# A change to a kernel

A Trainium2 kernel in raw Bass. Each change is traced through the code before it is run; then its result is given, and at the end why.

## The inputs

The reference program's inputs, by name, type and shape:

~~~text
x: float32 [4, 512, 512]
ctx_2048: float32 [4, 512, 512]
g_xattn: float32 [2]
g_ffn: float32 [2]
L0_xattn_Wi: float32 [1536, 16]
L0_xattn_bi: float32 [16]
L0_xattn_Wf: float32 [1536, 16]
L0_xattn_bf: float32 [16]
L0_xattn_ln_scale: float32 [512]
L0_ffn_gate_cp: float32 [8134]
L0_ffn_up_cp: float32 [8134]
L0_ffn_down_cp: float32 [8134]
L1_ffn_gate_w: float32 [2048, 512]
L1_ffn_up_w: float32 [2048, 512]
L1_ffn_down_w: float32 [512, 2048]
~~~

## The kernel

This version passes the check below. Parts that the changes do not touch are left out, as marked.

~~~python
from contextlib import ExitStack
import concourse.bass as bass
from concourse import mybir
import numpy as np
F32 = mybir.dt.float32
F16 = mybir.dt.float16
BF16 = mybir.dt.bfloat16
U32 = mybir.dt.uint32
U8 = mybir.dt.uint8
I32 = mybir.dt.int32
ALU = mybir.AluOpType
ACT = mybir.ActivationFunctionType
# ... lines 13 to 16 left out
B, S, D = 4, 512, 512
# ... lines 18 to 20 left out
NH, DH = 16, 32
HG = P // DH
VW = DH + 1
INTER = 2048
KI = INTER // P
def scoped(nc, used):
    def sem(name):
        used.append(nc.alloc_semaphore(name))
        return used[-1]
    return sem
class Tally:
    def __init__(self, eng, sem, it, per):
        self.eng, self.sem, self.it, self.per, self.n = eng, sem, it, per, 0
    def inc(self, ins):
        self.n += 1
        ins.then_inc(self.sem, 1)
    def wait(self):
        self.eng.wait_ge(self.sem, self.it * self.per + self.n)
# ... lines 39 to 60 left out
def mlstm_phase(nc, A, X, tg, CST, idf, idb, idh, spline, peaks, ROOM, used, stack):
# ... lines 62 to 65 left out
    sem = scoped(nc, used)
# ... lines 67 to 109 left out
    bias_loaded = sem("a_bias_loaded")
    consts_in, tanh_ready, eps_ready = sem("a_consts_in"), sem("a_tanh"), sem("a_eps")
    x_in, ctx_in, np_in = ([sem(f"a_{n}{b}") for b in range(B)] for n in ("x_in", "ctx_in", "np_in"))
    (w_loaded, pre_dve, pre_act, pre_pool, mv_ready, sd_ready, xn_ready, t_ready, t_taken, gates_ready,
     gates_taken, z_ready, az_ready, el_ready, v_ready, m_ready, p_ready, r_ready, uw_ready, tm_ready,
     tm_taken, dve_own) = (
        sem("a_" + n) for n in (
            "w_loaded", "pre_dve", "pre_act", "pre_pool", "mv", "sd", "xn", "t", "t_taken", "gates",
            "gates_taken", "z", "az", "el", "v", "m", "p", "r", "uw", "tm", "tm_taken", "dve_own"))
    (ctx_again, va_ready, ku_ready, out_ready, state_ready, state_taken, read_ready, read_taken, qk_ready, d_ready,
     c_ready, pv_done, o_taken, hc_ready, sq_ready, vr_ready, sv_ready, hv_ready, x_back, x_final, fin_own, ku_first, e_ready) = (
        sem("h_" + n) for n in (
# ... lines 122 to 131 left out
    with nc.Block() as block:
# ... lines 133 to 227 left out
        def _(act):
# ... lines 229 to 237 left out
            for b in range(B):
                if b >= 1 and b + 1 < B:
                    deviation(b + 1)
                for n in range(8 * b, 8 * b + 8):
                    act.wait_ge(t_ready, n + 1)
                    dst = (QT(b) if n % 8 < 4 else KT[:, b, :, :])[:, n % 4, :]
                    nc.scalar.copy(dst, ring[n % 6][:, :]).then_inc(t_taken, 1)
# ... lines 245 to 254 left out
            nc.scalar.copy(part(0), NM).then_inc(p_ready, 1)
# ... lines 256 to 259 left out
            for q in range(1, 3):
                act.wait_ge(r_ready, q)
                nc.scalar.copy(part(q), RR).then_inc(p_ready, 1)
# ... lines 263 to 272 left out
            def take_state(n):
# ... lines 274 to 276 left out
                for j in range(HG):
                    rows, cols = slice(DH * j, DH * j + DH), slice(VW * j, VW * j + VW)
                    ins = nc.scalar.activation(
                        SS[rows, n % 2, :, cols], T[0][rows, 0:STATES].rearrange("p (c f) -> p c f", c=NC - 1)[:, :, cols],
# ... lines 281 to 646 left out
SUB = 512
POLY = 4
# ... lines 649 to 657 left out
PIECES = 5
WINDOWS = PIECES - 1
WIDTH = 18
APART = 129
MOMS = PIECES * (POLY + 1)
N_RAW = WINDOWS * WIDTH
NF = N_RAW + MOMS
# ... lines 665 to 685 left out
def cubic(v0, s):
    return [[sum(BINOM[l][m] * v0 ** (l - m) * s ** m * BASIS[l, k] for l in range(m, 4)) for k in range(4)]
            for m in range(POLY)]
CT_HIGH, CT_LOW, CT_AGAIN, CT_ROWS = 0, 32, 64, 64 + PIECES * POLY
def stacked(select):
# ... lines 691 to 693 left out
    for at, part in ((CT_HIGH, high), (CT_LOW, high), (CT_AGAIN, low)):
        out[at:at + PIECES * POLY] = part
    return out
def class_constants():
    t, i = spline_grid()
    coefs = np.zeros((INTER, PIECES, POLY, 4))
    select = np.zeros((2, 2 * POLY + (PIECES - 2) * POLY, CLASSES, NF))
    second = np.zeros((NF, INTER), np.uint8)
    moments = np.zeros((D, CLASSES, 32))
    for c, (rows, knots, centre, regions, raw) in enumerate(row_classes()):
        at = slice(c * ROWS_C, (c + 1) * ROWS_C)
        phase = t[rows * D] - i[rows * D]
        for p in range(PIECES):
# ... lines 707 to 713 left out
            moments[a:e, c, p * (POLY + 1):(p + 1) * (POLY + 1)] = np.stack([*value[:3], high, value[3] - high], axis=1)
            for m in range(POLY + 1):
                select[0, p * POLY + min(m, POLY - 1), c, N_RAW + p * (POLY + 1) + m] = 4
        for f, (r, e) in enumerate(raw):
            if e >= D:
                continue
            for piece in range(2):
                p = r + piece
                select[piece, p * POLY:(p + 1) * POLY, c, f] = basis_values(e - centre[p])
            second[f, at] = e >= knots[:, r]
    coefs = coefs.reshape(INTER // P, P, PIECES, POLY, 4).transpose(1, 2, 0, 3, 4)
    moments = moments.reshape(KD, P, CLASSES * 32).transpose(1, 0, 2)
    index = ROW_ORDER.reshape(INTER // P, P).T
    return {"class_coefs": np.ascontiguousarray(coefs).astype(np.float32).reshape(P, -1),
            "class_select": stacked(select.transpose(1, 0, 2, 3).reshape(PIECES * POLY, -1)),
# ... lines 729 to 731 left out
def class_windows(cps):
    _, i = spline_grid()
    base = i.reshape(INTER, D)[ROW_ORDER, 0]
    at = np.clip(base[:, None] - 1 + np.arange(2 * POLY)[None, :], 0, N_CTRL - 1)
    w = np.stack([np.asarray(cp)[at] for cp in cps])
    return np.ascontiguousarray(w.reshape(2, INTER // P, P, 2 * POLY).transpose(2, 0, 1, 3))
# ... lines 738 to 766 left out
class SplineCoefficients:
    def __init__(self, nc, A, SCL, CO, scratch, stack):
# ... lines 769 to 772 left out
        self.CPW = sb("CPW", [P, 2, INTER // P, 2 * POLY])
        self.COEF = sb("COEF", [P, 2, 4, 4 * RC])
        self.CCOEF = sb("CCOEF", [P, PIECES, INTER // P, POLY, 4])
# ... lines 776 to 781 left out
        self.loaded, self.mx_ready, self.all_max, self.parts_ready, self.parts_stored, self.own = (
            nc.alloc_semaphore("k_" + n) for n in ("loaded", "mx", "all_max", "parts", "parts_stored", "own"))
    def load(self, sp):
# ... lines 785 to 788 left out
        sp.dma_start(self.CCOEF[:, :, :, :, :], self.A["class_coefs"].rearrange(
            "p (q n m k) -> p q n m k", q=PIECES, n=INTER // P, m=POLY)).then_inc(self.loaded, 16)
# ... lines 791 to 793 left out
            sp.dma_start(self.scratch[part].rearrange("a m (p c) -> p (a m) c", p=P),
                         self.PB[:, part, :, :, :].rearrange("p a m c -> p (a m) c")).then_inc(self.parts_stored, 16)
        sp.wait_ge(self.parts_stored, 48)
    def largest(self, pool):
        pool.wait_ge(self.mx_ready, 2)
        pool.partition_all_reduce(self.MXA[:, :], self.MX[:, :], P, RMAX).then_inc(self.all_max, 1)
    def vector_steps(self, v):
        WIN, CPW, COEF, CCOEF, TMP, CF, CO, PB, MX, MXA, SC, SCL = (
            self.WIN, self.CPW, self.COEF, self.CCOEF, self.TMP, self.CF, self.CO, self.PB, self.MX, self.MXA, self.SC, self.SCL)
        own, parts_ready = Tally(v, self.own, 0, 0), self.parts_ready
        def step(ins):
            own.inc(ins)
            own.wait()
        v.wait_ge(self.loaded, 64)
        v.tensor_reduce(MX[:, 0:2], CPW[:, :, :, :].rearrange("p t n q -> p t (n q)"), AX.X, ALU.max,
                        apply_absolute_value=True).then_inc(self.mx_ready, 1)
        v.tensor_reduce(MX[:, 2:3], WIN[:, :, :].rearrange("p k c -> p (k c)"), AX.X, ALU.max,
                        apply_absolute_value=True).then_inc(self.mx_ready, 1)
        for piece in range(2):
            step(v.tensor_tensor(TMP[:, :, :, :].rearrange("p m k c -> p m (k c)"),
                                 WIN[:, piece:piece + 4, :].rearrange("p k c -> p (k c)").unsqueeze(1).to_broadcast([P, 4, 4 * RC]),
                                 COEF[:, piece, :, :], ALU.mult))
            yield
            step(v.tensor_reduce(CF[:, piece, :, :], TMP[:, :, :, :].rearrange("p m k c -> p m c k"), AX.X, ALU.add))
            yield
        prod = TMP[:, :, :, :].rearrange("p m k c -> p (m k c)")[:, 0:INTER // P * POLY * 4].rearrange(
            "p (n m k) -> p n m k", m=POLY, k=4)
        for t in range(2):
            for p in range(PIECES):
                step(v.tensor_tensor(prod, CPW[:, t, :, p:p + 4].unsqueeze(2).to_broadcast([P, INTER // P, POLY, 4]),
                                     CCOEF[:, p, :, :, :], ALU.mult))
                step(v.tensor_reduce(CO[:, t, :, p * POLY:(p + 1) * POLY], prod, AX.X, ALU.add))
                if p != 2:
                    yield
        v.wait_ge(self.all_max, 1)
        step(v.tensor_scalar(MXA[:, :], MXA[:, :], 1e-30, None, ALU.max))
        step(v.tensor_scalar(SCL[:, :].bitcast(U32), MXA[:, :].bitcast(U32), 0x7F800000, None, ALU.bitwise_and))
        step(v.reciprocal(SC[:, :], SCL[:, :]))
        step(v.tensor_scalar(SC[:, 0:2], SC[:, 0:2], 1024.0, None, ALU.mult))
        step(v.tensor_scalar(SC[:, 2:3], SC[:, 2:3], 8192.0, None, ALU.mult))
        yield
        for t in range(2):
            step(v.tensor_scalar(CO[:, t, :, :], CO[:, t, :, :], SC[:, t:t + 1], None, ALU.mult))
        yield
        step(v.tensor_scalar(CF[:, :, :, :], CF[:, :, :, :], SC[:, 2:3], None, ALU.mult))
        v.tensor_copy(PB[:, 0, :, :, :], CF[:, :, :, :]).then_inc(parts_ready, 1)
        v.wait_ge(parts_ready, 1)
        yield
        step(v.tensor_tensor(CF[:, :, :, :], CF[:, :, :, :], PB[:, 0, :, :, :], ALU.subtract))
        v.tensor_copy(PB[:, 1, :, :, :], CF[:, :, :, :]).then_inc(parts_ready, 1)
        v.wait_ge(parts_ready, 2)
        yield
        step(v.tensor_tensor(CF[:, :, :, :], CF[:, :, :, :], PB[:, 1, :, :, :], ALU.subtract))
        v.tensor_copy(PB[:, 2, :, :, :], CF[:, :, :, :]).then_inc(parts_ready, 1)
CLASS_UNITS = 2 * INTER // SUB
DOWN_UNITS = RUNS // SUB
UNITS_W = CLASS_UNITS + DOWN_UNITS
QW = 2048
STATS_UNITS = (0, 1, 2, 3, 12, 13, 14, 15, 16, 17, 18, 19)
SPREAD_UNIT = 4
NORM_UNITS = (6, 7)
TURN_UNITS = (8, 9, 10, 11)
SCALE_UNIT = 20
MOMENT_UNITS = {2: (0, 0, 0), 3: (0, 0, 1), 4: (0, 1, 0), 5: (0, 1, 1), 14: (1, 0, 0), 15: (1, 0, 1), 16: (1, 1, 0), 17: (1, 1, 1)}
def spline_phase(nc, A, X, tg, CO, MV, RS, GW, W2, idf, scratch, natural, nat_stored, IDX, idx_loaded, features, quantiser, WF, used, stack):
    def sb(name, shape, dt=F32):
        return stack.enter_context(nc.sbuf_tensor(name, shape, dt))
    sem = nc.alloc_semaphore
    NAT = sb("NAT", [P, KI, 2, D], F16)
    PW = sb("PW", [24, P])
    PWB = sb("PWB", [24, P], BF16)
    SEL = sb("SEL", [CT_ROWS, 2, CLASSES, NF], F16)
    CT = sb("CT", [CT_ROWS, 2, INTER], F16)
    MKC = sb("MKC", [NF, INTER // 4], I32)
    RH = W2[0:24, :, :, :].rearrange("p k a c -> p (k a c)").bitcast(BF16).rearrange("p (q a c) -> p q a c", q=RUNS // QW, a=2)
    MK = sb("MK", [P, RUNS // 4], I32)
    ST = sb("STW", [P, TILES, 6])
    SD = sb("SDW", [P, TILES])
    EPS = sb("EPSW", [P, 1])
    PS = [stack.enter_context(nc.psum_tensor(f"SP{i}", [P, SUB], F32)) for i in range(6)]
# ... lines 874 to 879 stand in the diff
    CHUNKS = 2 * INTER // SUB
    nc.clear_and_free_semaphores(used)
    def chunk(j):
        return PS[j % 6]
    def unit(u):
        return PS[2 * ((u + 1) % 3)], PS[2 * ((u + 1) % 3) + 1]
    def rows(u):
        return NF if u < CLASS_UNITS else P
    def weights(u, part):
        if u < CLASS_UNITS:
            t, g = divmod(u, INTER // SUB)
            return GW[0:NF, t, part, g * SUB:(g + 1) * SUB]
        return NAT[:, u - CLASS_UNITS, part, :]
    ln = features.MQ[:, 0, :, :].rearrange("p a s -> p (a s)").bitcast(F32)
    with nc.Block() as block:
        @block.sync
        def _(sp):
            sp.dma_start(ln, A["L0_xattn_ln_scale"].rearrange("(a d) -> a d", a=1).to_broadcast([P, D])).then_inc(ln_loaded, 16)
            sp.dma_start(SEL[:, :, :, :], A["class_select"].rearrange("r (a c f) -> r a c f", a=2, c=CLASSES)).then_inc(loaded, 16)
            sp.dma_start(MKC[:, :], A["class_second"]).then_inc(loaded, 16)
            sp.dma_start(PW[:, :], A["spline_powers"]).then_inc(loaded, 16)
            features.load(sp)
            for q in range(RUNS // QW):
                cols = slice(q * QW, (q + 1) * QW)
                for n, (part, _) in enumerate(PARTS):
                    sp.dma_start(RH[4 * n:4 * n + 4, q, :, :],
                                 scratch[part, :, :, cols].rearrange("a m c -> m a c")).then_inc(rh_loaded, 16)
                sp.dma_start(MK[:, q * QW // 4:(q + 1) * QW // 4],
                             A["spline_second"][:, q * QW // 4:(q + 1) * QW // 4]).then_inc(rh_loaded, 16)
            features.keep_elements(sp, 0)
            features.near_elements(sp, 0)
            features.keep_moments(sp, 0)
            features.near_moments(sp, 0)
            sp.dma_start(IDX[:, :], A["class_rows"]).then_inc(idx_loaded, 16)
            for k in range(0, KI, 4):
                sp.wait_ge(wl_ready, CLASS_UNITS + k + 4)
                sp.dma_start(natural.rearrange("(k p) c -> p k c", p=P)[:, k:k + 4, :],
                             NAT[:, k:k + 4, :, :].rearrange("p k a c -> p k (a c)")).then_inc(nat_stored, 16)
                if k == 0:
                    features.keep_elements(sp, 1)
                elif k == 8:
                    features.keep_moments(sp, 1)
            features.near_elements(sp, 1)
            features.near_moments(sp, 1)
        @block.gpsimd
        def _(pool):
            pool.memset(CT[:, :, :], 0.0).then_inc(ct_zero, 1)
            heads = WF[:, :, :]
            pool.wait_ge(ln_loaded, 16)
            pool.tensor_scalar(ln, ln, tg[:, 0:1], -1.0, ALU.mult, ALU.mult).then_inc(x_scaled, 1)
            pool.wait_ge(x_scaled, 1)
            for half in range(2):
                cs = slice(2 * half, 2 * half + 2)
                hn, x = heads[:, cs, :], X[:, (B - 1) * NC + 2 * half:(B - 1) * NC + 2 * half + 2, :]
                pool.tensor_tensor(hn, hn, ln.unsqueeze(1).to_broadcast([P, 2, D]), ALU.mult).then_inc(x_scaled, 1)
                pool.wait_ge(x_scaled, half + 2)
                pool.tensor_tensor(x, x, hn, ALU.add).then_inc(x_final, 1)
            for u in range(UNITS_W):
                pool.wait_ge(wh_ready, u + 1)
                pool.tensor_tensor(weights(u, 1), WF[0:rows(u), u % 4, :], weights(u, 0), ALU.subtract).then_inc(wl_ready, 1)
        @block.scalar
        def _(act):
            def high(u):
                act.wait_ge(wf_selected, u + 1)
                nc.scalar.copy(weights(u, 0), WF[0:rows(u), u % 4, :]).then_inc(wh_ready, 1)
            act.wait_ge(eps_ready, 1)
            act.wait_ge(mv_ready, NC)
            nc.scalar.activation(SD[:, 0:NC], MV[:, 0:NC, 1], ACT.Sqrt, bias=EPS[:, 0:1]).then_inc(sd_ready, 1)
            act.wait_ge(ct_zero, 1)
            for j in range(CHUNKS):
                act.wait_ge(ct_ready, j + 1)
# ... lines 951 to 956 stand in the diff
                act.wait_ge(pp_ready, u + 1)
                if u >= 4:
                    act.wait_ge(wl_ready, u - 3)
                nc.scalar.copy(WF[0:rows(u), u % 4, :], unit(u)[0][0:rows(u), :]).then_inc(wf_copied, 1)
                if u:
                    high(u - 1)
                if u == SPREAD_UNIT:
                    act.wait_ge(mv_ready, 2 * NC)
                    nc.scalar.activation(SD[:, NC:2 * NC], MV[:, NC:2 * NC, 1], ACT.Sqrt, bias=EPS[:, 0:1]).then_inc(sd_ready, 1)
                if u in TURN_UNITS:
                    if u == TURN_UNITS[0]:
                        act.wait_ge(features.xq_kept, 16)
                    features.high(act, 1, [TURN_UNITS.index(u)], T)
                if u in MOMENT_UNITS:
                    b, m, part = MOMENT_UNITS[u]
                    if part:
                        if b and m == 0:
                            act.wait_ge(features.mq_kept, 16)
                        features.high_moments(act, b, [m], T)
                if u == SCALE_UNIT:
                    act.wait_ge(mv_ready, TILES)
                    nc.scalar.activation(SD[:, 2 * NC:TILES], MV[:, 2 * NC:TILES, 1], ACT.Sqrt, bias=EPS[:, 0:1]).then_inc(sd_ready, 1)
            high(UNITS_W - 1)
        @block.tensor
        def _(pe):
# ... lines 982 to 988 stand in the diff
            features.transposes(pe, 0, range(0, 2), T)
            features.transposes(pe, 0, range(2, 4), T)
            pe.wait_ge(loaded, 16 * 3)
            for u in range(UNITS_W):
                banks = unit(u)
                if u in TURN_UNITS:
                    features.transposes(pe, 1, [TURN_UNITS.index(u)], T)
                if u in MOMENT_UNITS:
                    b, m, part = MOMENT_UNITS[u]
                    if b == m == part == 0:
                        pe.wait_ge(features.cm_loaded, 16)
                    features.moments(pe, b, m, range(2 * part, 2 * part + 2), T)
                if u >= 3:
# ... lines 1002 to 1008 stand in the diff
                            last = pe.matmul(banks[piece][0:NF, n * ROWS_C:(n + 1) * ROWS_C], SEL[:, piece, c, :],
                                             CT[:, t, c * ROWS_C:(c + 1) * ROWS_C], start=True, stop=True)
                else:
                    q, n = divmod(u - CLASS_UNITS, QW // SUB)
                    if u == CLASS_UNITS:
                        pe.wait_ge(pw_ready, 1)
                        pe.wait_ge(rh_loaded, 16 * 7 * (RUNS // QW))
                    for piece in range(2):
                        last = pe.matmul(banks[piece][:, :], PWB[:, :], RH[:, q, piece, n * SUB:(n + 1) * SUB],
                                         start=True, stop=True)
                last.then_inc(pp_ready, 1)
        @block.vector
        def _(v):
            v.memset(EPS[:, :], 1e-5).then_inc(eps_ready, 1)
            for n in range(NC):
                v.bn_stats(ST[:, n, :], X[:, n, :]).then_inc(st_ready, 1)
            v.wait_ge(st_ready, NC)
            for n in range(NC):
                v.bn_aggr(MV[:, n, :], ST[:, n, :]).then_inc(mv_ready, 1)
            v.wait_ge(ct_zero, 1)
            for j in range(CHUNKS):
                if j == 6:
                    features.low(v, 0, range(0, 2), T)
                if j == 2:
                    v.wait_ge(sd_ready, 1)
                    v.reciprocal(RS[:, 0:NC], SD[:, 0:NC]).then_inc(eps_ready, 1)
                    v.wait_ge(eps_ready, 2)
                    features.norm(v, 0, range(NC))
                v.wait_ge(ct_high, j + 1)
                t, g = divmod(j, INTER // SUB)
# ... lines 1039 to 1045 stand in the diff
            for u in range(UNITS_W):
                if u == CLASS_UNITS:
                    v.wait_ge(rh_loaded, 16 * 7 * (RUNS // QW))
                v.wait_ge(wf_copied, u + 1)
                v.wait_ge(pp_ready, u + 1)
                at = u % (INTER // SUB) if u < CLASS_UNITS else u - CLASS_UNITS
                mask = (MKC if u < CLASS_UNITS else MK)[:, :].bitcast(U8)[:, at * SUB:(at + 1) * SUB]
                v.copy_predicated(WF[0:rows(u), u % 4, :], mask, unit(u)[1][0:rows(u), :]).then_inc(wf_selected, 1)
                if u in STATS_UNITS:
                    n = STATS_UNITS.index(u) + NC
                    if n == (B - 1) * NC:
                        v.wait_ge(x_final, 2)
                    v.bn_stats(ST[:, n, :], X[:, n, :]).then_inc(st_ready, 1)
                    if n in (2 * NC - 1, TILES - 1):
                        v.wait_ge(st_ready, n + 1)
                        for m in range(NC if n < 2 * NC else 2 * NC, n + 1):
                            v.bn_aggr(MV[:, m, :], ST[:, m, :]).then_inc(mv_ready, 1)
                if u in NORM_UNITS:
                    half = NORM_UNITS.index(u)
                    if half == 0:
                        v.wait_ge(sd_ready, 2)
                        v.reciprocal(RS[:, NC:2 * NC], SD[:, NC:2 * NC]).then_inc(eps_ready, 1)
                        v.wait_ge(eps_ready, 3)
                    features.norm(v, 1, range(2 * half, 2 * half + 2))
                if u in TURN_UNITS:
                    features.low(v, 1, [TURN_UNITS.index(u)], T)
                if u in MOMENT_UNITS:
                    b, m, part = MOMENT_UNITS[u]
                    if part:
                        features.low_moments(v, b, [m], T)
                if u == SCALE_UNIT:
                    quantiser.scales(v)
            v.wait_ge(sd_ready, 3)
            v.reciprocal(RS[:, 2 * NC:TILES], SD[:, 2 * NC:TILES]).then_inc(eps_ready, 1)
            v.wait_ge(eps_ready, 4)
BLK = 32
QT = 1024
QTILES = D * INTER // (P * QT)
def rounded(v, own, src, val, mag, inv, nb):
    blocks = lambda a: a.rearrange("p (n k) -> p n k", k=BLK)
    wide = lambda a: a.unsqueeze(2).to_broadcast([P, nb, BLK])
    own.inc(v.tensor_tensor(blocks(val), blocks(src), wide(inv), ALU.mult))
    own.wait()
    yield
    own.inc(v.tensor_scalar(mag.bitcast(U32), val.bitcast(U32), 0x7F800000, None, ALU.bitwise_and))
    own.wait()
    own.inc(v.tensor_scalar(mag, mag, 2.0 ** -6, 1.5 * 2.0 ** 20, ALU.max, ALU.mult))
    own.wait()
    yield
    own.inc(v.tensor_tensor(val, val, mag, ALU.add))
    own.wait()
    own.inc(v.tensor_tensor(val, val, mag, ALU.subtract))
    own.wait()
def quantise(v, own, src, val, mag, inv, scale, nb):
    yield from rounded(v, own, src, val, mag, inv, nb)
    yield
    blocks = val.rearrange("p (n k) -> p n k", k=BLK)
    own.inc(v.tensor_tensor(blocks, blocks, scale.unsqueeze(2).to_broadcast([P, nb, BLK]), ALU.mult))
    own.wait()
def quantised_layout(ws):
    gate_up = [w.reshape(2, INTER // (2 * P), P, KD, P).transpose(3, 0, 2, 1, 4) for w in ws[:2]]
    down = [ws[2].reshape(KD, P, QTILES, 2 * P).transpose(2, 1, 0, 3)]
    return np.ascontiguousarray(np.concatenate([w.reshape(QTILES, P, QT) for w in gate_up + down]))
Q_TILES = 3 * QTILES
Q_OWN = 7
Q_SLOTS = 3
PEAKS_B = Q_TILES // (B - 1)
class WeightPeaks:
    def __init__(self, nc, A, AM, MXA, stack):
        self.raw, self.AM, self.MXA = A["ffn1_weights"], AM, MXA
        self.VAL = stack.enter_context(nc.sbuf_tensor("VALP", [P, 2, QT], F32))
        self.MX = stack.enter_context(nc.sbuf_tensor("MXQ", [P, 3], F32))
        self.raw_loaded = [nc.alloc_semaphore(f"p_raw{i}") for i in range(2)]
        self.peak_ready, self.mx_ready, self.all_max = (nc.alloc_semaphore("p_" + n) for n in ("peak", "mx", "all_max"))
    def transfers(self, sp, first, last):
        for n in range(first, last):
            if n >= 2:
                sp.wait_ge(self.peak_ready, n - 1)
            sp.dma_start(self.VAL[:, n % 2, :], self.raw[n]).then_inc(self.raw_loaded[n % 2], 16)
    def peak(self, v, n):
# ... lines 1126 to 1157 left out
class WeightQuantiser:
# ... lines 1159 to 1161 left out
    def place(self, nc, A, store, stack):
# ... lines 1163 to 1168 left out
        sem = nc.alloc_semaphore
        self.raw_loaded = [sem(f"q_raw{i}") for i in range(Q_SLOTS)]
        self.stored = [sem(f"q_stored{i}") for i in range(2)]
        (self.rounded_ready, self.val_ready, self.qh_ready,
         self.ql_ready, self.tw_ready, self.tw_taken, self.own) = (sem("q_" + n) for n in (
# ... lines 1174 to 1232 left out
    def high(self, act, n):
# ... lines 1234 to 1236 left out
        self.nc.scalar.copy(self.Q[:, n % 2, 0, :], self.VAL[:, n % Q_SLOTS, :]).then_inc(self.qh_ready, 1)
# ... lines 1238 to 1245 left out
    def turned(self, act, n, banks):
        for part in range(2):
            act.wait_ge(self.tw_ready, 2 * n + part + 1)
            self.nc.scalar.copy(self.Q[:, n % 2, part, :], banks[part][:, :].bitcast(F16)).then_inc(self.tw_taken, 1)
# ... lines 1250 to 1346 left out
def ffn0_phase(nc, A, X, tg, idh, GW, W2, natural, nat_stored, IDX, idx_loaded, features, SCL, quantiser, ROOM, ctx_in, stack):
    def sb(name, shape, dt=F32):
        return stack.enter_context(nc.sbuf_tensor(name, shape, dt))
    sem = nc.alloc_semaphore
# ... lines 1351 to 1357 left out
    w2_loaded = [sem(f"c_w2{i}") for i in range(2)]
    (g_ready, u_ready, sg_ready, hm_ready, hh_ready, hl_ready, dn_ready, x_added, ds_ready) = (sem("c_" + n) for n in (
# ... lines 1360 to 1364 left out
    with nc.Block() as block:
# ... lines 1366 to 1411 left out
        def _(act):
# ... lines 1413 to 1417 left out
            def high(b, i):
                act.wait_ge(hm_ready, b * KI + i + 1)
                nc.scalar.copy(HH[:, i, :], HM[:, i % 2, :]).then_inc(hh_ready, 1)
# ... lines 1421 to 1446 left out
        def _(pe):
            def gate_up(b, i):
                c = i // (ROWS_C // P)
                banks, before = pair(b, i), 3 if b == 0 else 1
                rows, cols = slice(0, NF), slice(i * P, (i + 1) * P)
                if b or i >= before:
                    pe.wait_ge(sg_ready, b * KI + i - before + 1)
                for t in range(2):
                    if t == 1 and (b or i >= before):
                        pe.wait_ge(hm_ready, b * KI + i - before + 1)
                    for n, (lhs, rhs) in enumerate(((0, 0), (0, 1), (1, 0))):
                        last = pe.matmul(banks[t][:, :], GW[rows, t, lhs, cols], F[b % 2][rows, rhs, c, :],
# ... lines 1459 to 1571 left out
class Normaliser:
    def __init__(self, nc, X, stack, banks):
# ... lines 1574 to 1583 left out
        (self.sum_ready, self.all_ready, self.r_ready, self.rep_taken, self.o_taken, self.x_added) = (
            nc.alloc_semaphore("d_" + n) for n in ("sum", "all", "r", "rep_taken", "o_taken", "x_added"))
# ... lines 1586 to 1617 left out
class Tokens:
# ... lines 1619 to 1640 left out
    def high(self, act, tt):
        act.wait_ge(self.xv_ready, tt + 1)
        self.nc.scalar.copy(self.XQ[:, 0, :], self.XV).then_inc(self.xh_ready, 1)
    def turned(self, act, tt, par, bank):
        act.wait_ge(self.xt_ready, tt + 1)
        self.nc.scalar.copy(self.XT[par][:, :, :, :], bank).then_inc(self.xt_taken, 1)
# ... lines 1647 to 1685 left out
def attention_phase(nc, A, X, tg, idf, store, WH1, WL1, norm, tokens, ctx_in, stack):
    def sb(name, shape, dt=F32):
        return stack.enter_context(nc.sbuf_tensor(name, shape, dt))
    sem = nc.alloc_semaphore
# ... lines 1690 to 1711 left out
    half_loaded = sem("d_half_loaded")
    sum_ready, all_ready, r_ready, rep_taken, o_taken, x_added = (
        norm.sum_ready, norm.all_ready, norm.r_ready, norm.rep_taken, norm.o_taken, norm.x_added)
    (w_loaded, consts, cm_ready, cm_all, cs_ready, mv_ready, sd_ready, rs_ready, xn_ready, kh_ready, kl_ready,
     qh_ready, ql_ready, vt_turned, vt_ready, mx_ready, mx_taken, np_ready, nt_ready, mb_ready, s_ready, p_ready,
     o_ready, added, own_sem, pool_own) = (
        sem("d_" + n) for n in (
# ... lines 1719 to 1726 left out
    with nc.Block() as block:
# ... lines 1728 to 1809 left out
        def _(act):
# ... lines 1811 to 1827 left out
            def high(b, cs):
                act.wait_ge(xn_ready, b + 1)
                ins = nc.scalar.copy(Q2[:, b % 2, 0, cs, :], XN[:, cs, :])
# ... lines 1831 to 1835 left out
            def negated(g):
                act.wait_ge(nt_ready, g + 1)
                nc.scalar.copy(MB[:, g % 2, :], MX[:, 0, :]).then_inc(mb_ready, 1)
            def unscaled(pair):
# ... lines 1840 to 1842 left out
                nc.scalar.copy(OS[:, pair % OUTS, :], OB[:, :]).then_inc(o_taken, 1)
# ... lines 1844 to 1888 left out
        def _(pe):
# ... lines 1890 to 1914 left out
            def scores(k):
                g, step = divmod(k, 8)
                b, c, j = g // 2, 2 * (g % 2) + step // NC, k % NC
                cols = slice(j * P, (j + 1) * P)
# ... lines 1919 to 1925 left out
                for i, (kp, qp) in enumerate(((0, 0), (1, 0), (0, 1))):
                    for par, r in enumerate(half):
                        pe.matmul(bank[:, par, :], K2[r, b % 2, kp, c, cols], Q2[r, b % 2, qp, c, :], start=(i == 0), stop=False)
# ... lines 1929 to 2112 left out
def ffn1_phase(nc, A, X, tg, idh, store, WH, WL, SCL, orr, stored, norm, tokens, stack):
    def sb(name, shape, dt=F32):
        return stack.enter_context(nc.sbuf_tensor(name, shape, dt))
    sem = nc.alloc_semaphore
# ... lines 2117 to 2131 left out
    (gu_ready, sg_ready, h_ready, hv_ready, hh_ready, hl_ready, ht_ready, ht_taken, dn_ready, x_added, ds_ready,
     h_own) = (sem("f_" + n) for n in (
         "gu", "sg", "h", "hv", "hh", "hl", "ht", "ht_taken", "dn", "x_added", "ds", "h_own"))
    up_loaded, down_loaded = sem("f_up_loaded"), sem("f_down_loaded")
    IC = INTER // 512
    with nc.Block() as block:
# ... lines 2138 to 2156 left out
        def _(act):
            def hidden(n, qs):
                for q in qs:
                    act.wait_ge(ht_ready, n * 4 + q + 1)
                    nc.scalar.copy(HT[:, q, :, :, :], T[q % 2][:, :, :, :]).then_inc(ht_taken, 1)
            def stage(tt, par=0, gate_up=True, quant=True, down=True, more=True):
# ... lines 2163 to 2174 left out
                if quant:
                    act.wait_ge(hv_ready, tt)
                    nc.scalar.copy(HQ[:, 0, :], V[:, :]).then_inc(hh_ready, 1)
# ... lines 2178 to 2194 left out
            for h in range(2):
                act.wait_ge(hv_ready, TILES + h)
                cols = slice(h * INTER // 2, (h + 1) * INTER // 2)
                nc.scalar.copy(HQ[:, 0, cols], V[:, cols]).then_inc(hh_ready, 1)
# ... lines 2199 to 2266 left out
        def _(v):
# ... lines 2268 to 2310 left out
            def quant_last(tt):
# ... lines 2312 to 2317 left out
                cols = [slice(h * INTER // 2, (h + 1) * INTER // 2) for h in range(2)]
                rows = [slice(h * n, (h + 1) * n) for h in range(2)]
                for h, top in ((0, HX[:, 3:4]), (1, HX[:, 0:1])):
                    ha = HA[:, rows[h]]
                    v.wait_ge(h_ready, tt * IC + 2 * h + 4)
                    step(v.tensor_reduce(ha, H[:, cols[h]].rearrange("p (n k) -> p n k", k=BLK), AX.X, ALU.max,
# ... lines 2324 to 2327 left out
                    parts = rounded(v, own, H[:, cols[h]], V[:, cols[h]], M[:, cols[h]], HI[:, rows[h]], n)
# ... lines 2329 to 2338 left out
                for h in range(2):
                    blocks = V[:, cols[h]].rearrange("p (n k) -> p n k", k=BLK)
                    step(v.tensor_tensor(blocks, blocks, HA[:, rows[h]].unsqueeze(2).to_broadcast([P, n, BLK]), ALU.mult))
                    v.sem_inc(hv_ready, 1)
                for h in range(2):
                    v.wait_ge(hh_ready, tt + h + 1)
                    v.tensor_tensor(HQ[:, 1, cols[h]], V[:, cols[h]], HQ[:, 0, cols[h]], ALU.subtract).then_inc(hl_ready, 1)
# ... lines 2346 to 2410 left out
def build_program(nc, A, out):
    with ExitStack() as top:
# ... lines 2413 to 2421 left out
        CO = top.enter_context(nc.sbuf_tensor("CO", [P, 2, INTER // P, PIECES * POLY], F32))
# ... lines 2423 to 2481 left out
~~~

## The check

Each version is built for the chip and then run in the instruction-level simulator with its race detector on. The run must end, and the outputs must be finite and agree with the reference within bounds. A version can fail by a data race, a semaphore race, a deadlock, NaN or inf, wrong values, a read of memory that it has not written, or a refusal by the build. The simulator fills memory that was never written with NaN and refuses most reads of bytes that still belong to an earlier tile.

## Change 1, to the kernel above

~~~diff
--- before.py
+++ after.py
@@ -874,6 +874,7 @@
     T = [stack.enter_context(nc.psum_tensor(f"ST{i}", [P, SUB], F32)) for i in range(2)]
     ln_loaded, x_scaled, x_final = sem("b_ln"), sem("b_x_scaled"), sem("b_x_final")
     loaded, pw_ready, rh_loaded = sem("b_loaded"), sem("b_pw"), sem("b_rh")
+    ct_again = sem("b_ct_again")
     (ct_zero, ct_ready, ct_high, ct_rest, pp_ready, wf_copied, wf_selected, wh_ready, wl_ready, st_ready, mv_ready,
      sd_ready, eps_ready) = (sem("b_" + n) for n in (
          "ct_zero", "ct", "ct_high", "ct_rest", "pp", "wf_copied", "wf_selected", "wh", "wl", "st", "mv", "sd", "eps"))
@@ -951,6 +952,8 @@
                 t, g = divmod(j, INTER // SUB)
                 nc.scalar.copy(CT[CT_HIGH:CT_HIGH + PIECES * POLY, t, g * SUB:(g + 1) * SUB],
                                chunk(j)[0:PIECES * POLY, :]).then_inc(ct_high, 1)
+                nc.scalar.copy(CT[CT_AGAIN:CT_AGAIN + PIECES * POLY, t, g * SUB:(g + 1) * SUB],
+                               chunk(j)[0:PIECES * POLY, :]).then_inc(ct_again, 1)
             features.high(act, 0, range(0, KD), T)
             act.wait_ge(x_final, 2)
             for u in range(UNITS_W):
@@ -982,7 +985,8 @@
             for j in range(CHUNKS):
                 t, g = divmod(j, INTER // SUB)
                 if j >= 6:
-                    pe.wait_ge(ct_rest, 2 * (j - 5))
+                    pe.wait_ge(ct_rest, j - 5)
+                    pe.wait_ge(ct_again, j - 5)
                 for n in range(SUB // P):
                     last = pe.transpose(chunk(j)[0:PIECES * POLY, n * P:(n + 1) * P], CO[:, t, g * (SUB // P) + n, :], idf)
                 last.then_inc(ct_ready, 1)
@@ -1002,7 +1006,8 @@
                     pe.wait_ge(wf_selected, u - 2)
                 if u < CLASS_UNITS:
                     t, g = divmod(u, INTER // SUB)
-                    pe.wait_ge(ct_rest, (8, 12, 16)[min(u, 2)])
+                    pe.wait_ge(ct_rest, (4, 6, 8)[min(u, 2)])
+                    pe.wait_ge(ct_again, (4, 6, 8)[min(u, 2)])
                     for piece in range(2):
                         for n in range(SUB // ROWS_C):
                             c = g * (SUB // ROWS_C) + n
@@ -1039,7 +1044,6 @@
                 n, cols = PIECES * POLY, slice(g * SUB, (g + 1) * SUB)
                 v.tensor_tensor(CT[CT_LOW:CT_LOW + n, t, cols], chunk(j)[0:n, :], CT[CT_HIGH:CT_HIGH + n, t, cols],
                                 ALU.subtract).then_inc(ct_rest, 1)
-                v.tensor_copy(CT[CT_AGAIN:CT_AGAIN + n, t, cols], CT[CT_HIGH:CT_HIGH + n, t, cols]).then_inc(ct_rest, 1)
             features.low(v, 0, range(2, 4), T)
             v.wait_ge(loaded, 16 * 3)
             v.tensor_copy(PWB[:, :], PW[:, :]).then_inc(pw_ready, 1)
~~~

### Trace

1. Hunks in order.
 - Hunk 1 allocates a semaphore `ct_again`, named "b_ct_again".
 - Hunk 2 adds a ScalarE copy from PSUM `chunk(j)` rows 0:20 into `CT` rows 64:84, incrementing `ct_again`.
 - Hunk 3 replaces the bank-reuse wait `2 * (j - 5)` on `ct_rest` with `j - 5` on both semaphores.
 - Hunk 4 replaces the class-unit waits (8, 12, 16) with (4, 6, 8) on both.
 - Hunk 5 removes the VectorE copy of `CT_HIGH` rows to `CT_AGAIN` rows, leaving one `ct_rest` increment per chunk.

2. The new name. "b_ct_again" differs from `ctx_again` of the earlier phase in both variable and string. It is bound before the Block. One more semaphore against the 256 on the core, of which some are reserved, cannot be summed from the printed lines, and the growth is one.

3. Operand legality and value of the new copy. ScalarE can read PSUM and write SBUF. The output starts at partition 64 with 20 rows, inside `CT_ROWS` = 84. The input is fp32 in PSUM and the output fp16. The removed copy put `CT_HIGH`, the fp16 rounding of the same `chunk(j)`, into these rows. The new copy rounds `chunk(j)` itself with the same instruction and dtypes, so the values agree with the `CT_HIGH` rows that the removed copy put there. `act.wait_ge(ct_zero, 1)` precedes the loop, so the memset cannot land over these rows. Closed.

4. Semaphore counts. CHUNKS = 2 * 2048 / 512 = 8. VectorE raises `ct_rest` once per chunk, to 8; ScalarE raises `ct_again` once per chunk, to 8. Each has one incrementing engine. At j = 6 PE waits for 1 and 1, so chunk 0 in PS[0] has been read by both engines; at j = 7 it waits for 2 and 2, releasing PS[1]. The first ScalarE read of the same bank precedes `ct_high`, on which VectorE's read depends. Closed.

5. Class units. Unit 0 uses PS[2], PS[3] and needs CT chunks 0 to 3: waits of 4 and 4 cover the operands and the reads of chunks 2 and 3. Unit 1 uses PS[4], PS[5] and waits for 6: chunks 4 and 5 are read. Unit 2 uses PS[0], PS[1], last held by chunks 6 and 7, and waits for 8. Units 4 to 7 read t = 1 after a wait for 8. All three row groups of `CT` are written first. Closed.

6. Deadlock? ScalarE at chunk j waits only `ct_ready`, j + 1. PE at j = 6 needs chunk 0's `ct_rest` and `ct_again`, neither of which needs chunk 6. VectorE's other work at j = 2 and j = 6 is unchanged. No cycle is added.

7. Neighbours of the added instruction. ScalarE for chunk 0 issues
 `chunk(j)[0:PIECES * POLY, :]).then_inc(ct_high, 1)`
 and then the second copy, reading PS[0] rows 0:20 again. VectorE runs `v.wait_ge(ct_high, j + 1)` and then `v.tensor_tensor(CT[CT_LOW:CT_LOW + n, t, cols], chunk(j)[0:n, :], ...)`, also reading PS[0] rows 0:20. Does anything order the second ScalarE read against the VectorE read? `ct_high` fires on the first copy only. `ct_again` is waited on by PE alone, and `ct_rest` by PE alone; ScalarE never waits on `ct_rest`. So nothing does.

8. Is a read against a read harmless? On PSUM the Trainium skill's page "PSUM — Partial Sum Buffer" states that two different engines accessing one bank and 32-partition quadrant at once raise `PSUM_COLLISION`, and counts a ScalarE read with a VectorE read. Both accesses are the same bank, quadrant 0. Both are released by the completion of the first copy, and each walks 512 columns, so overlap is likely at j = 0, where VectorE may already be waiting. Before the change the only ScalarE read of the bank finished before `ct_high`, and the `CT_AGAIN` copy read SBUF. The pairing is therefore new. The same holds at j = 1 (PS[1]) through j = 5.

9. Other banks. Elsewhere in this phase the unit loop splits engines by bank: ScalarE reads `unit(u)[0]` and VectorE `unit(u)[1]`, which the change leaves alone. The SBUF side of the new copy, rows 64:84, overlaps no VectorE access now that the removed line is gone.

10. Weighing. Counts, operands and values hold. The one fault is the unordered pair of reads of `chunk(j)` by ScalarE and VectorE in one bank and quadrant, reached first at chunk 0. The remaining doubt is whether the detector treats two reads as a bank conflict. The forecast is a PSUM bank conflict reported as a race.

Verdict before the run: it fails with a data race (chance of passing: 27 in 100).

### Result

The version failed with a data race.

~~~text
PsumBankConflict: PSUM bank conflict (core 0): DVE READ(SP0) and the earlier Activation READ(SP0) both use PSUM bank 0, partitions 0-31, and nothing orders them: the earlier instruction is Activation instruction #385 and engine DVE is only synchronized with Activation instructions through #384.
Prior Instruction I-3283 : ACT TensorCopy out=[dt.float16@CT_set+262144:[[4096, 20], [1, 512]]] in=[dt.float32@SP0_set:[[512, 20], [1, 512]]]  update:S[b_ct_again]++1
Current Instruction I-3688 : DVE TensorTensor wait:S[b_ct_high]>=1 out=[dt.float16@CT_set+131072:[[4096, 20], [1, 512]]] in=[dt.float32@SP0_set:[[512, 20], [1, 512]], dt.float16@CT_set:[[4096, 20], [1, 512]]] op=AluOpType.subtract  update:S[b_ct_rest]++1
~~~

## Trying a fix

Steps 7 and 8 found this: Activation instruction #385 is the copy raising `b_ct_again`, while the VectorE subtract in bank 0, partitions 0-31, is ordered only through #384. VectorE needs `ct_again` at `j + 1` before that subtract; the one line covers every chunk.

~~~diff
--- before.py
+++ after.py
@@ -1041,4 +1041,5 @@
                     features.norm(v, 0, range(NC))
                 v.wait_ge(ct_high, j + 1)
+                v.wait_ge(ct_again, j + 1)
                 t, g = divmod(j, INTER // SUB)
                 n, cols = PIECES * POLY, slice(g * SUB, (g + 1) * SUB)
~~~

With the added wait, both ScalarE reads of `chunk(j)` finish before VectorE reads it, and ScalarE's next copy uses another bank. Only ScalarE raises `ct_again`, once per chunk, so the counts 1 to 8 hold and later increments are ordered behind those counted. ScalarE's two copies wait for no VectorE work of the same chunk, so no cycle appears. PE's waits still cover bank reuse and all three row groups. The remaining risk is a hidden second fault in code not printed. Chance of passing: 95 in 100.

The patched version passed the check.

The run confirms that awaiting `ct_again` before VectorE's subtract removes the reported conflict, and no second fault showed; the patched version was not run on a chip. The patch cures the fault and keeps ScalarE's copy from PSUM. It gives up the overlap of that copy with VectorE's subtract. PE's two `ct_again` waits are now implied by its `ct_rest` waits. The printed lines show no other place to mend.

## Why change 1 failed

Two engines may not access one PSUM bank and 32-partition quadrant at once, two reads included. The rule comes from the message and from the PSUM page of the Trainium skill. Before the change, ScalarE's single read of the bank ended before `ct_high`, and the third row group was copied from SBUF.

A chip would be harmed whenever the two reads overlap, which is likely. The skill's measurements of this pairing show the error raised and mostly wrong data for the readers. No chip run of this kernel is given (not run).

The trace in hindsight. The forecast before the first run was right, and steps 7 and 8 decided it. The recount holds: CHUNKS is 8, units 0, 1 and 2 wait for 4, 6 and 8, and j = 6 waits for 1 on each semaphore. Two side statements are false, and neither touches the verdict. Step 5 says unit 0 "needs CT chunks 0 to 3", but with t = 0 and g = 0 its matmuls read the columns of chunk 0 alone, and the wait of 4 is needed for the banks of chunks 2 and 3. Step 8 says both accesses are "released by the completion of the first copy", but only VectorE's read waits on `ct_high`; the second ScalarE copy carries no wait and follows in queue order. Step 10's doubt, "whether the detector treats two reads as a bank conflict", is settled by the failing run: it does. Step 2 rightly left the semaphore total open, because the printed lines cannot give it; the build got past that point, and the patched version adds no semaphore.

To carry over. When a change adds an access, read or write, to a PSUM bank and 32-partition quadrant that another engine also reads or writes, check that a wait orders the two accesses, directly or through other waits. A semaphore raised by an earlier instruction on the copying engine does not cover the later one.
